# A change to a kernel

A Trainium2 kernel in raw Bass. Each change is traced through the code before it is run; then its result is given, and at the end why.

## The inputs

From the reference program:

~~~python
kernel_name = 'mk_decoder_preln_d1_seqx_r4_7b4e37'
~~~

The reference program's inputs, by name, type and shape:

~~~text
x: float32 [2, 512, 1024]
ctx_4096: float32 [2, 1024, 1024]
L0_attn_Wq: float32 [1024, 4096]
L0_attn_Wk: float32 [1024, 1024]
L0_attn_Wv: float32 [1024, 1024]
L0_attn_Wo: float32 [4096, 1024]
L0_xattn_x1_scale: float32 [1]
L0_xattn_x1_zp: float32 [1]
L0_xattn_x2_scale: float32 [1]
L0_xattn_x2_zp: float32 [1]
L0_ffn_A_w: float32 [512, 1024]
L0_ffn_B_w: float32 [1024, 512]
L0_ffn_Wq_w: float32 [16, 1024]
L0_ffn_keys: float32 [64, 16]
~~~

## The kernel

This version passes the check below. Parts that the changes do not touch are left out, as marked.

~~~python
from contextlib import ExitStack
import numpy as np
import concourse.bass as bass
from concourse import mybir
BACC = {"dynamic_dma_scratch_size": 2048}
P = 128
ALU = mybir.AluOpType
ACT = mybir.ActivationFunctionType
F32 = mybir.dt.float32
F32R = mybir.dt.float32r
BF16 = mybir.dt.bfloat16
HEAD = 128
# ... lines 13 to 49 left out
UNITS = 64
HALVES = 16
SEQ = ("P1", "P6", "P2", "P7", "P5", "P4", "P3")
NARROW_HEADS = ([("q", h) for h in range(4, 16, 2)] + [("k", 4)] + [("q", h) for h in range(16, 26, 2)] + [("k", 6)]
                + [("q", h) for h in range(26, 32, 2)])
NARROW = len(NARROW_HEADS)
JOBS = 7 * NARROW
PLACES = [(1, 1)] + [(u, p) for u in range(2, UNITS)
                     for p in ((0, 1, 2) if u in (3, 5, 8, 12, 16) else (0,) if u in (50, 52, 55) else (0, 1))]
JOB_AT = {pl: j for j, pl in enumerate(PLACES[:JOBS])}
JOB_UNIT = [u for u, p in PLACES[:JOBS]]
LAST_JOB_UNIT = JOB_UNIT[-1]
SHORT = [u for u in range(2, LAST_JOB_UNIT + 1) if (u, 1) not in JOB_AT]
# ... lines 63 to 65 left out
PAIRS = 8
FIRST_STEPS = 2 * PAIRS
STEP_AT = {(u, p): 2 * n + p for n, u in enumerate(range(UNITS + 1 - PAIRS, UNITS + 1)) for p in (0, 1)}
# ... lines 69 to 71 left out
def build(nc, x, ctx_in, Wq, Wk, Wv, Wo, x1s, x1z, x2s, x2z, A_w, B_w, Wr, keys, cos_in, sin_in, out):
    NB, S, D = x.shape
# ... lines 74 to 76 left out
    H = S
# ... lines 78 to 86 left out
    with ExitStack() as whole:
        sb, _ = hold(whole)
        ident = sb("ident", [P, P], F32)
        late = sb("late", [P, 2, P], BF16)
        identb, one = late[:, 0, :], late[:, 1, :]
        pair_kept = late[:].rearrange("p n c -> p (n c)").bitcast(F32)
# ... lines 93 to 100 left out
        banks = whole.enter_context(nc.psum_tensor("banks", [P, 8, 512], F32))
        qk_dram = nc.dram_tensor("qk_dram", [GROUPS * (HPG + 1), NB, P, H], F32, kind="Internal").ap()
        v_dram = nc.dram_tensor("v_dram", [NB * S, GROUPS * HEAD], F32, kind="Internal").ap()
        o_dram = {n: nc.dram_tensor(f"o_{n}", [2 * PAIRS, P, H], F32, kind="Internal").ap()
# ... lines 105 to 112 left out
        with ExitStack() as second:
# ... lines 114 to 128 left out
            n_u = sb2("n_u", [P, 2, H], F32)
# ... lines 130 to 141 left out
            narrow = (nraw, ((hi_a, hi_b), (lo_a, lo_b)), n_u, n_turn, n_sin, n_ta, n_p1)
        with ExitStack() as third:
# ... lines 144 to 146 left out
            w00 = sb3("w00", [P, 2 * PAIRS, H], F32)
# ... lines 148 to 150 left out
            oa = [sb3(f"oa_{n}", [P, 2, 2, H], F32R) for n in ("hi", "lo")]
            p1 = sb3("p1", [P, TPB, H], F32)
            ob = [sb3(f"ob_{n}", [P, 2, 2, H], F32R) for n in ("hi", "lo")]
            oraw = sb3("oraw", [P, 2, 2, H], F32)
            outp = (w00, w11, w10, w01, oa, p1, ob, oraw)
# ... lines 156 to 159 left out
        with ExitStack() as es:
# ... lines 161 to 171 left out
            with ExitStack() as sems:
                attention(nc, hold(es), sems, x_t, Wq, Wk, Wv, Wo, cos_in, sin_in, (x1s, x1z, x2s, x2z),
                          ctx_in.rearrange("b k n -> (b k) n"), qk_dram, v_dram, o_dram, A_w, B_w, pair_kept, proj, heads,
# ... lines 175 to 216 left out
def attention(nc, held, es, x_t, Wq, Wk, Wv, Wo, cos_in, sin_in, quant_in, ctx_rows, qk_dram, v_dram, o_dram,
# ... lines 218 to 225 left out
    nraw, nrings, n_u, n_turn, n_sin, n_ta, n_p1 = narrow
    w00, w11, w10, w01, oa, p1, ob, oraw = outp
# ... lines 228 to 259 left out
    job_done, job_p1, job_read, turn_made = sem("job_done"), sem("job_p1"), sem("job_read"), sem("turn_made")
# ... lines 261 to 263 left out
    o_in = [sem(f"o_in{n}") for n in range(2)]
    fa_hi, fb_hi, fa_lo, fb_lo = sem("fa_hi"), sem("fb_hi"), sem("fa_lo"), sem("fb_lo")
    first_done, first_read = sem("first_done"), sem("first_read")
    oa_hi, ob_hi, oa_lo, ob_lo = sem("oa_hi"), sem("ob_hi"), sem("oa_lo"), sem("ob_lo")
    step_done, out_read, wt_first, wt_sum = sem("step_done"), sem("out_read"), sem("wt_first"), sem("wt_sum")
    Z2, R2 = scal[:, 3:4], calc[:, 1:2]
    def as32(ap):
        return ap.bitcast(F32)
# ... lines 272 to 315 left out
    def jobs_of(u):
        return [JOB_AT[u, p] for p in (0, 1, 2) if (u, p) in JOB_AT]
# ... lines 318 to 322 left out
    def turning_job(u):
        return 7 * panel_of("q", 4 * (u // 8) + u % 4) + 5 + batch_of(u) if u >= 8 else None
    def steps_of(u):
        return [STEP_AT[u, p] for p in (0, 1) if (u, p) in STEP_AT]
    def job_bank(j):
        return banks[:, 6 + j % 2, :]
# ... lines 329 to 338 left out
    def made_half(b, i):
        return (n_u[:, 1, :] if i else n_sin[:]) if b else n_turn[:, i, :]
# ... lines 341 to 347 left out
        k = 4 * (u // 8) + u % 4
        return k // (2 * PAIRS), k % (2 * PAIRS)
    def o_names(u):
        return O_STORES[batch_of(u), o_place(u)[0]]
    def o_count(u):
        return 16 * sum(len(o_names(v)) for v in range(u % 2, u + 1, 2))
    def score_tile(i):
        s, c = SCORE_AT[i]
        return score[:, s, c:c + P * (i + 1)]
    def step_bank(m, t):
        return banks[:, 4 * (m % 2) + t, :]
    def step_banks(m, tp):
        return banks[:, 4 * (m % 2) + 2 * tp:4 * (m % 2) + 2 * tp + 2, :]
    def w01_pair(q):
# ... lines 362 to 367 stand in the diff
    block = es.enter_context(nc.Block())
    @block.sync
    def _(sp):
        def load_w(s, names):
            W, col = (Wk, 0) if s == 0 else (Wq, 0) if s in TURNED else (Wv, s // 2)
            for name in names:
                f0 = col * 512 + int(name[1]) * 256
                k0 = int(name[2]) * 512
                sp.dma_start(quarter(s, name).rearrange("p (k c) -> p k c", k=KH),
                             W[k0:k0 + 512, f0:f0 + 256].rearrange("(k p) c -> p k c", p=P)
                             ).then_inc(w_in[s % 2][QUARTER[name]], 16)
        def store(s, c, fb):
            n = tile_no(s, c, fb)
            i, j = int(c[1]), int(c[2])
# ... lines 382 to 400 left out
        def load_q(u):
            if u >= 2:
                sp.wait_ge(q_lo, u - 1)
            if u >= 8:
                sp.wait_ge(q_kept[batch_of(u)], 64 * (panel_of("q", 4 * (u // 8) + u % 4) + 1))
            sp.dma_start(q_raw[:, u % 2, :], qk_dram[GROUPS + 4 * (u // 8) + u % 4, batch_of(u)]
                         ).then_inc(q_in[u % 2], 16)
# ... lines 408 to 415 left out
        def keep_turned(j):
# ... lines 417 to 420 left out
            sp.wait_ge(turn_made, 2 * e + b + 1)
# ... lines 422 to 425 left out
        def keep_out(u):
# ... lines 427 to 429 left out
            for name in o_names(u):
                sp.dma_start(o_dram[name][o_place(u)[1]], o_st[u % 2][:]).then_inc(o_kept[u % 2], 16)
# ... lines 432 to 436 left out
        def load_wo_early(n):
            which, q = WO_PIECES[n]
            if q == 0:
                sp.wait_ge(job_done, JOBS - (4, 1, 3, 0)[which])
            if which == 0:
                load_wo(w00, 0, 0, w00_in[q // 4], q)
            elif which == 1:
                load_wo(w10, 2 * PAIRS, 0, w10_in[q // 4], q)
            elif which == 2:
                load_wo(w11, 2 * PAIRS, 1, w_in[q // 4][q % 4], q)
            else:
                load_wo(w01, 0, 1, w01_in[q // 4], q)
        def load_first(f):
            if f == 0:
# ... lines 451 to 467 stand in the diff
            if q == 0 and name[0] == "S":
                sp.wait_ge(s_added[name], 16 * {"S1": 3, "S2": 7, "S3": 4, "S4": 10}[name])
            elif q == PAIRS - 2 and name in ("S1", "S2", "S4"):
                sp.wait_ge(s_added[name], 16 * {"S1": 4, "S2": 8, "S4": 12}[name])
# ... lines 472 to 478 stand in the diff
                sp.wait_ge(c_quant, n - 1)
            sp.dma_start(raw[:, n % 2, :], ctx_rows[n * P:(n + 1) * P, :]).then_inc(ctx_in[n % 2], 16)
        for t in range(TPB):
            sp.dma_start(resid[:, t, :], x_t[t]).then_inc(x_in[t], 16)
        load_w(0, ("A00", "A01"))
        for t in range(TPB, TT):
            sp.dma_start(resid[:, t, :], x_t[t]).then_inc(x_in[t], 16)
        load_w(1, ("A00",))
        load_w(0, ("A10", "A11"))
        load_w(1, ("A01", "A10", "A11"))
        sp.dma_start(cos[:], cos_in).then_inc(tables_in, 16)
        sp.dma_start(sin[:], sin_in).then_inc(tables_in, 16)
        for n, v in enumerate(quant_in):
            sp.dma_start(scal[:, n:n + 1], v.rearrange("(a b) -> a b", a=1).to_broadcast([P, 1])).then_inc(scal_in, 16)
        for s, c in BLOCKS:
            if (s, c) == (LASTP, "C10"):
# ... lines 495 to 497 left out
                load_kv(0)
                load_q(0)
                load_q(1)
            if (s, c) == (LASTP, "C01"):
                load_q(2)
            store(s, c, 0)
            store(s, c, 1)
            if s + 2 < PANELS and c == "C10":
                sp.wait_ge(w_lo, AT[s, "P4"] + 1)
                load_w(s + 2, ("A11", "A10"))
            if s + 2 < PANELS and c == "C11":
                sp.wait_ge(w_lo, AT[s, "P3"] + 1)
                load_w(s + 2, ("A00", "A01"))
            if (s, c) == (LASTP, "C10"):
# ... lines 512 to 524 stand in the diff
                keep_turned(JOB_AT[u - 1, 0])
            if tight:
                load_q(u + 2)
            if u == LAST_JOB_UNIT + 1:
                load_first(3)
            if u % 4 == 1 and half_of(u) + 1 < HALVES:
                load_kv(half_of(u) + 1)
# ... lines 532 to 539 stand in the diff
                if (u - 1, p) in JOB_AT:
                    keep_turned(JOB_AT[u - 1, p])
            for f in steps_of(u + 1):
                if f >= 4:
                    load_first(f)
            if u > LAST_JOB_UNIT + 1:
                keep_out(u - 2)
            if u > JOB_UNIT[JOBS - 5]:
                for n in range(early, min(early + 2, EARLY)):
                    load_wo_early(n)
                early = min(early + 2, EARLY)
        load_step(0)
        load_step(1)
        keep_out(UNITS - 2)
        keep_out(UNITS - 1)
        sp.wait_ge(mix_done, UNITS)
        for n in range(early, EARLY):
            load_wo_early(n)
        for s in range(2, STEPS):
# ... lines 559 to 563 left out
            if s == 4 * PAIRS - 4:
                sp.wait_ge(o_kept[0], o_count(UNITS - 2))
# ... lines 566 to 581 left out
    def _(pool):
        link = Links(pool, pool_link)
# ... lines 584 to 589 left out
        def w_low(n):
            s, p = ORDER[n]
            pool.wait_ge(w_hi, n + 1)
            nc.gpsimd.tensor_tensor(wring[:, 1, n % 3, :], factor(s, p), as32(wring[:, 0, n % 3, :]),
# ... lines 594 to 617 left out
        def k_low(h):
            pool.wait_ge(kv_hi, 2 * h + 1)
            nc.gpsimd.tensor_tensor(kT[1][:, h % 2, :], kv_raw[:, 0, :], as32(kT[0][:, h % 2, :]),
                                    ALU.subtract).then_inc(kv_lo, 1)
        def v_low(h):
            pool.wait_ge(kv_hi, 2 * h + 2)
            nc.gpsimd.tensor_tensor(vv[1][:, h % 2, :, :], kv_raw[:, 1, :].rearrange("p (j c) -> p j c", c=HEAD),
                                    as32(vv[0][:, h % 2, :, :]), ALU.subtract).then_inc(kv_lo, 1)
        def q_low(u):
            pool.wait_ge(q_hi, u + 1)
            nc.gpsimd.tensor_tensor(qh[1][:, u % 2, :], q_raw[:, u % 2, :], as32(qh[0][:, u % 2, :]),
                                    ALU.subtract).then_inc(q_lo, 1)
        def narrow_low(j):
            pool.wait_ge(n_hi, j + 1)
            nc.gpsimd.tensor_tensor(split(n_ring(1, j)), n_factor(j), split(as32(n_ring(0, j))), ALU.subtract
# ... lines 633 to 653 left out
        def turn_added(j):
# ... lines 655 to 657 left out
            pool.wait_ge(job_read, 6 * e + j % 7)
            x, y = made_half(b, 0), made_half(b, 1)
            if b:
                nc.gpsimd.tensor_tensor(x, q_made[:, 1, :], x, ALU.subtract)
                nc.gpsimd.tensor_tensor(y, y, q_made[:, 0, :], ALU.add).then_inc(turn_made, 1)
            else:
                nc.gpsimd.tensor_tensor(x, x, q_made[:, 0, :], ALU.subtract)
                nc.gpsimd.tensor_tensor(y, q_made[:, 1, :], y, ALU.add).then_inc(turn_made, 1)
        def accumulate(name, source, g, before):
# ... lines 667 to 669 left out
            nc.gpsimd.dma_start(out=o_dram[name][k:k + 4].rearrange("k p c -> (k p) c"),
                                in_=o_dram[source][k:k + 4].rearrange("k p c -> (k p) c"),
                                accum_op=ALU.add, max_dma_last_dim=8192).then_inc(s_added[name], 16)
        def accumulate_negated(g, n):
            if n == 0:
                for v in (8 * g + 6, 8 * g + 7):
                    pool.wait_ge(o_kept[v % 2], o_count(v))
            if g < 4:
                accumulate(("S4", "S2", "S3")[n], "S1", g, g)
            else:
                accumulate(("S4", "S2", "S1")[n], "N11", g, (4 + 2 * (g - 4) + 1, g, g - 4)[n])
        def accumulate_plain(g):
            for n in (8 * g + 2, 8 * g + 3):
                pool.wait_ge(o_kept[n % 2], o_count(n))
# ... lines 684 to 690 stand in the diff
        w_low(1)
        w_low(2)
        weight_sum(0, "S1")
        w_low(3)
        pool.wait_ge(ln_out_v, 5)
        weight_sum(0, "S3")
        for t in range(TPB):
            t1(t)
        pool.wait_ge(t_sum, 2 * TPB)
        w_low(4)
        for t in range(TPB):
            t4(t)
        weight_sum(0, "S2")
        for n in range(5, len(ORDER)):
# ... lines 705 to 721 left out
        for u in range(UNITS):
            if (u - 1, 0) in JOB_AT and u - 1 < LAST_JOB_UNIT and u % 4 != 3:
                turn_added(JOB_AT[u - 1, 0])
            if u == LAST_JOB_UNIT + 1:
                first_low(1)
            if u >= 1 and u + 1 < UNITS:
# ... lines 728 to 730 left out
            for p in (1, 2):
                if (u - 1, p) in JOB_AT:
                    turn_added(JOB_AT[u - 1, p])
            for j in jobs_of(u + 1)[1:]:
                narrow_low(j)
            if u == LAST_JOB_UNIT:
                first_low(0)
                turn_added(JOBS - 1)
            elif u == LAST_JOB_UNIT + 1:
# ... lines 740 to 744 left out
            if u % 4 == 2:
                if (u, 0) in JOB_AT:
                    turn_added(JOB_AT[u, 0])
# ... lines 748 to 773 left out
    def _(act):
        link = Links(act, act_link)
# ... lines 776 to 793 left out
        def fill_high(f):
            act.wait_ge(fill_turned, f + 1)
            nc.scalar.copy(fill_place(f, 0), fill_bank(f)).then_inc(fill_hi, 1)
        def w_high(n):
# ... lines 798 to 804 left out
            nc.scalar.copy(wring[:, 0, n % 3, :], factor(s, p)).then_inc(w_hi, 1)
        def keep_p1(s, fbs=(0, 1)):
            for fb in fbs:
                act.wait_ge(p_done, done(s, "P1", fb))
                nc.scalar.copy(p1_copy(s, fb), alpha(s, fb)).then_inc(p1_read, 1)
        def k_high(h):
            act.wait_ge(kv_in, 32 * h + 32)
            nc.scalar.copy(kT[0][:, h % 2, :], kv_raw[:, 0, :]).then_inc(kv_hi, 1)
        def v_high(h):
            nc.scalar.copy(vv[0][:, h % 2, :, :], kv_raw[:, 1, :].rearrange("p (j c) -> p j c", c=HEAD)
                           ).then_inc(kv_hi, 1)
        def q_high(u):
# ... lines 817 to 819 left out
            nc.scalar.copy(qh[0][:, u % 2, :], q_raw[:, u % 2, :]).then_inc(q_hi, 1)
        def narrow_high(j):
            e, p = j // 7, SEQ[j % 7]
            if j < 2:
                act.wait_ge(p_done, done(LASTP, "P4", 1))
            elif j < 4:
                act.wait_ge(p_done, done(LASTP, "P5", 1))
            else:
                act.wait_ge(job_done, j - 3)
            if p in ("P1", "P2", "P4"):
                act.wait_ge(n_in[e % 2][int(FACTOR[p][2])], 16 * (e // 2 + 1))
            else:
                act.wait_ge(n_sum, 4 * e + SUMS[{"P6": "S2", "P7": "S3", "P5": "S1", "P3": "S4"}[p]])
            nc.scalar.copy(split(n_ring(0, j)), n_factor(j)).then_inc(n_hi, 1)
        def keep_job(j):
            if SEQ[j % 7] == "P1":
                act.wait_ge(job_done, j + 1)
# ... lines 837 to 852 stand in the diff
                nc.scalar.copy(p1[:, 2 + n, :], banks[:, 6 + n, :]).then_inc(first_read, 1)
        def step_high(s):
            m, q = s // PAIRS, s % PAIRS
            act.wait_ge(o_in[s % 2], 16 * (FIRST_STEPS // 2 + s // 2 + 1))
            if s < 2:
# ... lines 858 to 864 stand in the diff
                act.wait_ge(w_in[q // 4][q % 4], 16 * (PANELS // 2) + 16)
            elif OUT[m] == "P5":
                act.wait_ge(wt_first, q + 1)
            else:
                act.wait_ge(wt_sum, PAIRS * {"P6": 0, "P7": 1, "P4": 2}[OUT[m]] + q + 1)
            nc.scalar.copy(ob[0][:, s % 2, :, :], out_factor(m, q)).then_inc(ob_hi, 1)
        def probs_high(u):
            for c in range(3):
                act.wait_ge(turn_done, 3 * u + c + 1)
                if c == 0 and u > 0:
                    act.wait_ge(mix_done, u)
                nc.scalar.copy(pT[0][:, chunk_at(u, c):chunk_at(u, c) + CHUNK_WIDTH[c]],
                               turned_chunk(turned, mixed, c)).then_inc(pT_hi, 1)
        def exps(u):
# ... lines 879 to 940 left out
        q_high(0)
        v_high(0)
        q_high(1)
        for u in range(UNITS):
            if u > 0:
                probs_high(u - 1)
                for p in (1, 2):
                    if (u - 1, p) in JOB_AT:
                        keep_job(JOB_AT[u - 1, p])
                if u + 1 < UNITS:
                    q_high(u + 1)
            if u == LAST_JOB_UNIT + 1:
                first_high(1)
            if u not in SHORT:
# ... lines 955 to 960 stand in the diff
                    narrow_high(j)
            if u > 0:
# ... lines 963 to 969 stand in the diff
            if (u + 1, 1) in STEP_AT and u > LAST_JOB_UNIT:
                first_high(STEP_AT[u + 1, 1])
            if u % 4 == 2 and half_of(u) + 1 < HALVES:
                k_high(half_of(u) + 1)
                v_high(half_of(u) + 1)
        probs_high(UNITS - 1)
        step_high(0)
        keep_out(UNITS - 1)
        keep_second_pass()
        for s in range(1, STEPS):
            step_high(s)
            n = s - 4 * PAIRS
            if 1 <= n:
                keep_ctx(n - 1)
# ... lines 984 to 993 left out
    def _(dve):
        link = Links(dve, dve_link)
# ... lines 996 to 1008 left out
        def fill_low(f):
            dve.wait_ge(fill_hi, f + 1)
            nc.vector.tensor_tensor(fill_place(f, 1), fill_bank(f), as32(fill_place(f, 0)),
# ... lines 1012 to 1075 left out
            if s in TURNED:
                c01_sum(s, fb)
                c01_turn(s, fb)
            else:
                dve.wait_ge(p_done, done(s, "P3", fb))
                dve.wait_ge(u_read, 4 * s + fb + 1)
                slot_free(n)
                nc.vector.tensor_tensor(qst[slot_of(n)], gamma(s, fb), u_copy(s, 2, fb), ALU.add).then_inc(made, 1)
        def job_turned(b, with_sin, with_cos):
            nc.vector.tensor_tensor(with_sin, b, sin[:], ALU.mult)
            nc.vector.tensor_tensor(with_cos, b, cos[:], ALU.mult).then_inc(job_read, 1)
        def read_begun(u):
            return u in SHORT and (u - 1, 1) in JOB_AT and SEQ[JOB_AT[u - 1, 1] % 7] == "P5"
        def begin_read(j):
            e = j // 7
# ... lines 1091 to 1096 stand in the diff
                return
            dve.wait_ge(job_done, j + 1)
            dve.wait_ge(job_p1, e + 1)
            if p == "P6":
                nc.vector.tensor_tensor(n_u[:, 0, :], b, n_p1[:], ALU.add).then_inc(job_read, 1)
            elif p == "P7":
                if e:
                    dve.wait_ge(q_kept[1], 64 * e)
                nc.vector.tensor_tensor(n_u[:, 1, :], b, n_p1[:], ALU.add).then_inc(job_read, 1)
            elif p == "P2":
                if e:
                    dve.wait_ge(q_kept[0], 64 * e)
                job_turned(b, made_half(0, 1), made_half(0, 0))
            elif p == "P5":
                if not begun:
                    begin_read(j)
                link(nc.vector.tensor_tensor(b, b, n_u[:, 1, :], ALU.add))
                job_turned(b, made_half(1, 0), made_half(1, 1))
            elif p == "P4":
                if e:
                    dve.wait_ge(turn_made, 2 * e)
                else:
                    for n in (2, 3):
                        dve.wait_ge(st[n], 16 * ((TILES - 8) // 4 + 4))
# ... lines 1121 to 1129 stand in the diff
            dve.wait_ge(root_ready, h + 3)
            row_scale_out(nc, lnw, rstd, ts, link)
            link(nc.vector.tensor_scalar(scl[:, 0, ts], rstd[:, ts], calc[:, 0:1], None, ALU.mult))
            link(nc.vector.tensor_tensor(lnw[:, 2, ts], moments[:, ts, 0], scl[:, 0, ts], ALU.mult))
            nc.vector.tensor_scalar(scl[:, 1, ts], lnw[:, 2, ts], -1.0, scal[:, 1:2], ALU.mult,
                                    ALU.add).then_inc(scl_done, 1)
        def probs_low(u):
            for c in range(3):
                sl = slice(chunk_at(u, c), chunk_at(u, c) + CHUNK_WIDTH[c])
                dve.wait_ge(pT_hi, 3 * u + c + 1)
                nc.vector.tensor_tensor(pT[1][:, sl], turned_chunk(turned, mixed, c), as32(pT[0][:, sl]),
                                        ALU.subtract).then_inc(pT_lo, 1)
        def peaks(u):
            for n, i in enumerate(TILE_ORDER):
                w = P * (i + 1)
# ... lines 1145 to 1154 left out
        def normalise(u):
            dve.wait_ge(exp_done, 4 * u + 1)
            nc.vector.reciprocal(inv[:, 3:4], total[:, 3:4]).then_inc(inv_done, 1)
            if read_begun(u):
                begin_read(JOB_AT[u - 1, 1])
# ... lines 1160 to 1162 left out
            dve.wait_ge(o_copied, u)
            dve.wait_ge(mix_done, u + 1)
            link(nc.vector.tensor_copy(pair_kept, turned[:, 1, P:2 * P]))
            nc.vector.tensor_tensor(mixed[:, H - P:H], mixed[:, H - P:H], pair_kept, ALU.add)
            nc.vector.tensor_tensor(o_st[0][:, H - P:H], o_st[0][:, H - P:H], turned[:, 1, 0:P],
                                    ALU.subtract if batch_of(u) else ALU.add).then_inc(pair_added, 1)
        def first_weight_low(f):
            q = f % PAIRS
            dve.wait_ge(fb_hi, f + 1)
            nc.vector.tensor_tensor(ob[1][:, f % 2, :, :], w00[:, 2 * q:2 * q + 2, :], as32(ob[0][:, f % 2, :, :]),
                                    ALU.subtract).then_inc(fb_lo, 1)
        def keep_first_pass():
            dve.wait_ge(first_done, PAIRS)
            for n in range(2):
                nc.vector.tensor_copy(p1[:, n, :], banks[:, 6 + n, :]).then_inc(first_read, 1)
# ... lines 1178 to 1184 stand in the diff
                                    ALU.subtract).then_inc(ob_lo, 1)
        def wt(m, q):
            b00, b10, b11, b01 = (w00[:, 2 * q:2 * q + 2, :], w10[:, 2 * q:2 * q + 2, :], w11[:, 2 * q:2 * q + 2, :],
                                  w01_pair(q))
            if m == 0:
                dve.wait_ge(w01_in[q // 4], 64)
                nc.vector.tensor_tensor(b01, b01, b00, ALU.subtract).then_inc(wt_first, 1)
            elif m == 1:
                dve.wait_ge(wt_first, q + 1)
                nc.vector.tensor_tensor(b11, b11, b01, ALU.subtract).then_inc(wt_sum, 1)
            elif m == 2:
                dve.wait_ge(wt_sum, q + 1)
                nc.vector.tensor_tensor(b00, b11, b00, ALU.subtract).then_inc(wt_sum, 1)
            else:
# ... lines 1199 to 1316 left out
        for u in range(UNITS):
            if u > 0:
# ... lines 1319 to 1321 left out
                if u == LAST_JOB_UNIT + 3:
                    first_weight_low(STEP_AT[u, 1])
                probs_low(u - 1)
            peaks(u)
            if u == 0:
                c11(LASTP, 1)
            if u == 1:
                c01(LASTP, 1)
            if u in SHORT:
                normalise(u)
            if (u - 1, 2) in JOB_AT:
                read_job(JOB_AT[u - 1, 2])
            elif (u - 1, 1) in JOB_AT:
                read_job(JOB_AT[u - 1, 1], read_begun(u))
            if (u, 1) in STEP_AT and u != LAST_JOB_UNIT + 3:
# ... lines 1337 to 1348 stand in the diff
                keep_first_pass()
            if (u + 1, 0) in STEP_AT:
                first_weight_low(STEP_AT[u + 1, 0])
        probs_low(UNITS - 1)
        first_weight_low(FIRST_STEPS - 1)
        for s in range(STEPS):
            m, q = s // PAIRS, s % PAIRS
            step_low(s)
            if 4 <= s < 4 + PAIRS:
                wt(0, s - 4)
            if 1 <= m < 4:
                wt(m, q)
            elif m >= 4:
                quant_ctx(s - 4 * PAIRS)
# ... lines 1363 to 1382 left out
    def _(pe):
# ... lines 1384 to 1507 left out
        def job(j):
# ... lines 1509 to 1512 left out
            elif i < 2:
                pe.wait_ge(job_read, 6 * (e - 1) + 5 + i)
            elif i == 2:
                pe.wait_ge(job_p1, e + 1)
            else:
                pe.wait_ge(job_read, 6 * e + i - 2)
            opens = p in ("P1", "P6", "P5", "P3")
            for k in range(KH):
                for n, (a, c) in enumerate(PASSES):
                    ins = nc.tensor.matmul(job_bank(j), n_ring(a, j)[:, k * P:(k + 1) * P], xc[:, XI[p], c, k, :],
                                           start=(opens and k == 0 and n == 0), stop=(k == KH - 1 and n == 2),
                                           skip_group_check=True)
            ins.then_inc(job_done, 1)
        def first_step(f):
            q = f % PAIRS
            pe.wait_ge(fa_lo, f + 1)
            pe.wait_ge(fb_lo, f + 1)
            if f == 0:
                pe.wait_ge(job_read, 6 * NARROW)
            if f == PAIRS:
                pe.wait_ge(first_read, 2)
            for k in range(2):
                for n in range(2):
                    for i, (a, c) in enumerate(PASSES):
                        ins = nc.tensor.matmul(banks[:, 6 + n, :], oa[a][:, f % 2, k, n * P:(n + 1) * P],
                                               ob[c][:, f % 2, k, :], start=(q == 0 and k == 0 and i == 0),
                                               stop=(q == PAIRS - 1 and k == 1 and i == 2), skip_group_check=True)
            ins.then_inc(first_done, 1)
        def place(u, n):
            if (u, n) in JOB_AT:
                job(JOB_AT[u, n])
            if (u, n) in STEP_AT:
                first_step(STEP_AT[u, n])
        def step(s):
# ... lines 1547 to 1549 left out
            if s == 0:
                pe.wait_ge(pT_lo, 3 * UNITS)
                pe.wait_ge(masked_done, 4 * UNITS)
            if s == PAIRS:
                pe.wait_ge(o_copied, UNITS)
# ... lines 1555 to 1557 left out
            for k in range(2):
                for t in range(TPB):
                    for i, (a, c) in enumerate(PASSES):
                        ins = nc.tensor.matmul(step_bank(m, t), oa[a][:, s % 2, k, t * P:(t + 1) * P],
                                               ob[c][:, s % 2, k, :], start=(q == 0 and k == 0 and i == 0),
# ... lines 1563 to 1585 left out
        product(0, "P5", (0,))
        fills(range(26, 28))
        product(0, "P5", (1,))
        for s, p in ORDER[5:-2]:
            product(s, p)
        product(LASTP, "P5", (0,))
        for u in range(UNITS):
            scores(u)
            if u == 0:
                product(LASTP, "P5", (1,))
                product(LASTP, "P3", (0,))
            if u == 1:
                product(LASTP, "P3", (1,))
            place(u - 1, 2)
            place(u, 0)
# ... lines 1601 to 1608 stand in the diff
            step(s)
        pe.wait_ge(out_read, 10)
        pe.wait_ge(one_made, 1)
def ln_bank(score, turned, n):
    b = score[:, n % 4, :] if n % 4 < 3 else turned[:, 0, :]
    return b.rearrange("p (k c) -> p k c", c=P)
def turned_chunk(turned, mixed, c):
    return turned[:, c, :] if c < 2 else mixed[:, 0:256]
def mix_and_experts(nc, held, es, out_t, Wr, keys, bT, resid, ident, identb, stats, moments, rstd, lnw, mean_rstd,
                    scal, calc, scl, one, raw, a_rows, b_rows, q2, ctx_pairs, q1, row_sum, banks, KT, TT, TPB, H):
    sb, sem = held
    D = KT * P
    N = EXPERTS * RANK
    NT = N // P
    NB = TT // TPB
# ... lines 1624 to 1738 left out
    def _(act):
# ... lines 1740 to 1750 left out
        def copy_turned(t):
            act.wait_ge(q_turned, t + 1)
            if t == 2:
                act.wait_ge(p_done, PB["mul", 2 * (t - 2) + 1] + 1)
            nc.scalar.copy(q1T[:, t % 2, :, :], qb).then_inc(q_copied, 1)
        def high(kind, f):
            act.wait_ge(f_turned, LB[kind, f] + 1)
            if kind == "x" and f >= 2:
                act.wait_ge(z_done, f // 2)
            if kind == "z" and f >= 1:
                act.wait_ge(p_done, PB["out", 2 * f - 1] + 1)
            if kind == "k":
                nc.scalar.copy(keysT[:], filled(kind, f)[0:ROUTER, 0, 0:EXPERTS]).then_inc(f_hi, 1)
            else:
                nc.scalar.copy(target(kind, f)[0], filled(kind, f)).then_inc(f_hi, 1)
        def read_product(t):
            for half in range(2):
                m = 2 * t + half
                act.wait_ge(p_done, PB["mul", m] + 1)
                act.wait_ge(row_done, t + 1)
                if m >= 2:
                    act.wait_ge(m_added, m - 1)
                nc.scalar.activation(part[:, half, :], pb[PB["mul", m] % 2], ACT.Identity,
                                     bias=rowterm[:, t:t + 1], scale=S12).then_inc(m_read, 1)
# ... lines 1775 to 1788 left out
            act.wait_ge(peak_done, t + 1)
            nc.scalar.activation(weight[:, 0, :], seen[:], ACT.Exp, bias=peak[:, 0:1]).then_inc(exp_done, 1)
        def highs(kind, fills):
            for f in fills:
                high(kind, f)
        column_term(0)
        column_term(1)
        copy_turned(0)
        column_term(2)
        column_term(3)
        highs("a", range(2))
        copy_turned(1)
        high("a", 2)
        scale_tile(2)
# ... lines 1803 to 1817 stand in the diff
        root(1)
        highs("b", range(2, 4))
        read_product(2)
        normalise(1)
        highs("b", range(4, 6))
        exponentials(0)
        highs("x", (2, 3))
        high("z", 0)
        root(2)
        normalise(2)
        highs("b", range(6, 8))
        read_product(3)
        scale_tile(4)
        exponentials(1)
        highs("x", (4, 5))
        read_product(4)
        root(3)
        high("z", 1)
        normalise(3)
        scale_tile(5)
        for i in range(2, TT):
# ... lines 1839 to 1842 left out
            if 2 < i < TT - AHEAD:
                read_product(i + AHEAD)
            if i > 2:
                high("z", i - 1)
# ... lines 1847 to 1855 left out
        high("z", TT - 1)
    @block.vector
    def _(dve):
        link = Links(dve, dve_link)
# ... lines 1860 to 1872 left out
        def quantise(t):
            if t >= 2:
                dve.wait_ge(v_scaled, t - 1)
            if t >= 2:
                if t - 2 < BY_PE:
                    dve.wait_ge(q_turned, t - 1)
                else:
                    dve.wait_ge(q_moved, 16 * (t - 1 - BY_PE))
            round_rows(nc, v1[:, t % 2, :], q1[:, t % 2, :], row_sum[:, t:t + 1], link).then_inc(v_quant, 1)
        def low(kind, f):
            dve.wait_ge(f_hi, LB[kind, f] + 1)
            if kind == "k":
                dve.wait_ge(f_lo, LB[kind, f])
                dve.sem_inc(f_lo, 1)
                return
            h, l = target(kind, f)
            nc.vector.tensor_tensor(l, filled(kind, f), h.bitcast(F32), ALU.subtract).then_inc(f_lo, 1)
        def row_term(t):
            if t >= 1:
                dve.wait_ge(v_quant, t)
            nc.vector.tensor_scalar(rowterm[:, t:t + 1], row_sum[:, t:t + 1], ROW, None, ALU.mult).then_inc(row_done, 1)
# ... lines 1894 to 1899 left out
        def product_stats(t):
            dve.wait_ge(m_added, 2 * t + 2)
            row_stats(nc, resid, stats, moments, t, link)
            row_scale_in(nc, moments, lnw, slice(t, t + 1), var3)
# ... lines 1904 to 1930 left out
            ins.then_inc(z_gated, 1)
        def add_out(t, half):
            sl = slice(half * 512, half * 512 + 512)
            n = PB["out", 2 * t + half]
            dve.wait_ge(p_done, n + 1)
            nc.vector.tensor_tensor(resid[:, t, sl], pb[n % 2], resid[:, t, sl], ALU.add).then_inc(o_added, 1)
        def lows(kind, fills):
            for f in fills:
                low(kind, f)
        for n in (1, 0):
            ts = slice(TPB + 2 * n, TPB + 2 * n + 2)
            nc.vector.tensor_tensor(resid[:, ts, 0:512], resid[:, ts, 0:512], banks[:, 4 + 2 * n:6 + 2 * n, :],
                                    ALU.subtract).then_inc(last_read, 1)
        quantise(1)
# ... lines 1945 to 1958 stand in the diff
                                ALU.subtract).then_inc(mT_lo, 1)
        lows("a", range(6, 8))
        lows("x", range(2))
        late_stats(TPB + 1)
        add_product(1)
        product_stats(1)
        row_term(2)
        lows("b", range(2))
        scale_of(1)
        quantise(3)
        lows("b", range(2, 4))
        add_product(2)
        lows("b", range(4, 6))
        gate(0)
        lows("x", (2, 3))
        product_stats(2)
        low("z", 0)
        scale_of(2)
        row_term(3)
# ... lines 1978 to 1980 left out
        quantise(4)
        row_term(4)
# ... lines 1983 to 1986 left out
        product_stats(3)
# ... lines 1988 to 1990 left out
        low("z", 1)
        for i in range(2, TT):
            if 2 < i < TT - AHEAD:
                add_product(i + AHEAD)
            if i > 2:
                low("z", i - 1)
            if i == 3:
                late_scale(1)
            if i + AHEAD < TT:
                product_stats(i + AHEAD)
            if i + 3 < TT:
                quantise(i + 3)
                row_term(i + 3)
# ... lines 2004 to 2012 left out
        low("z", TT - 1)
# ... lines 2014 to 2016 left out
    def _(pe):
# ... lines 2018 to 2023 left out
        def turn_fill(kind, f):
            b = filled(kind, f)
            if kind == "a" and f < 2:
                pe.wait_ge(last_read, 2)
            if kind == "z":
                if f == 0:
                    pe.wait_ge(q_copied, BY_PE)
            elif IN_LB[kind, f] >= 3:
                pe.wait_ge(f_lo, LB[in_lb[IN_LB[kind, f] - 3]] + 1)
            if kind == "x":
                if f % 2 == 0:
                    pe.wait_ge(n_done, f // 2 + 1)
                blocks = [(b[:, k, :], norm[:, (4 * (f % 2) + k) * P:(4 * (f % 2) + k + 1) * P]) for k in range(4)]
            elif kind == "a":
                blocks = [(b[:, k, :], a_rows[:, f // 2, (4 * (f % 2) + k) * P:(4 * (f % 2) + k + 1) * P])
                          for k in range(4)]
            elif kind == "b":
                blocks = [(b[:, j, :], b_rows[:, f, j * P:(j + 1) * P]) for j in range(NT)]
            elif kind == "k":
                pe.wait_ge(k_in, 16)
                blocks = [(b[0:ROUTER, 0, 0:EXPERTS], kraw[:])]
            else:
                pe.wait_ge(z_gated, f + 1)
                blocks = [(b[:, j, :], zg[:, j * P:(j + 1) * P]) for j in range(NT)]
            for dst, src in blocks:
                rows = src.shape[0]
                ins = nc.tensor.transpose(dst, src, ident[0:rows, 0:rows])
            ins.then_inc(f_turned, 1)
        def turn_quantised(t):
            if t == 0:
                pe.wait_ge(last_read, 1)
            if t >= 1:
                pe.wait_ge(v_quant, t)
                pe.wait_ge(q_copied, t)
            for k in range(KT):
                ins = nc.tensor.transpose(qb[:, k, :], q1[:, t % 2, k * P:(k + 1) * P], identb[:])
            ins.then_inc(q_turned, 1)
# ... lines 2061 to 2125 left out
        def turn_fills(kind, fills):
            for f in fills:
                turn_fill(kind, f)
        def column_sum(n):
            for k in range(KT // 2):
                ins = nc.tensor.matmul(banks[:, n, :], one[:],
                                       ctx_pairs[:, (n // 2) * (KT // 2) + k, (n % 2) * 512:(n % 2) * 512 + 512],
                                       start=(k == 0), stop=(k == KT // 2 - 1))
            ins.then_inc(sum_done, 1)
        column_sum(0)
        column_sum(1)
        turn_quantised(0)
        column_sum(2)
        column_sum(3)
        turn_fills("a", range(2))
        turn_quantised(1)
        turn_fill("a", 2)
# ... lines 2143 to 2154 stand in the diff
                multiply(i + AHEAD)
            if i == 0:
                turn_fills("b", range(2))
            if i >= 1:
                turn_fill("z", i - 1)
            hidden(i, range(0, KT // 2))
            if i == 0:
                turn_fills("b", range(2, 4))
            if i == 1:
                turn_fills("b", range(6, 8))
            hidden(i, range(KT // 2, KT))
            if i == 0:
                turn_fills("b", range(4, 6))
            if i + 1 < TT:
                turn_fills("x", (2 * i + 2, 2 * i + 3))
# ... lines 2170 to 2173 left out
        turn_fill("z", TT - 1)
# ... lines 2175 to 2198 left out
~~~

## The check

Each version is built for the chip and then run in the instruction-level simulator with its race detector on. The run must end, and the outputs must be finite and agree with the reference within bounds. A version can fail by a data race, a semaphore race, a deadlock, NaN or inf, wrong values, a read of memory that it has not written, or a refusal by the build. The simulator fills memory that was never written with NaN and refuses most reads of bytes that still belong to an earlier tile.

## Change 1, to the kernel above

~~~diff
--- before.py
+++ after.py
@@ -362,6 +362,10 @@
         return w01[:, 2 * q:2 * q + 2, :]
     def w_pair(m, q):
         return {"P2": w10, "P3": w11, "P6": w11, "P7": w00, "P4": w10}[OUT[m]][:, 2 * q:2 * q + 2, :]
+    def first_rows(f):
+        return oraw[:, 0, :, (f % 2) * 256:(f % 2) * 256 + 256]
+    def step_rows(s):
+        return oraw[:, (s + 1) % 2, :, :]
     def out_factor(m, q):
         return w01_pair(q) if OUT[m] == "P5" else w_pair(m, q)
     STEPS = PAIRS * len(OUT)
@@ -451,17 +455,19 @@
                 for n in (26, 27):
                     sp.wait_ge(o_kept[n % 2], o_count(n))
             if f < 2:
-                sp.wait_ge(job_read, 6 * NARROW - 1 + f)
+                sp.wait_ge(job_read, 6 * NARROW - 1)
             if f >= 2:
                 sp.wait_ge(fa_lo, f - 1)
             q, half = f % PAIRS, f // PAIRS
-            sp.dma_start(oraw[:, f % 2, :, 0:256],
+            sp.dma_start(first_rows(f),
                          o_dram["A00"][2 * q:2 * q + 2, :, half * 256:half * 256 + 256].rearrange("k p c -> p k c")
                          ).then_inc(o_in[f % 2], 16)
         def load_step(s):
             m, q = s // PAIRS, s % PAIRS
-            if s < 2:
-                sp.wait_ge(fa_lo, FIRST_STEPS - 1 + s)
+            if s == 0:
+                sp.wait_ge(job_read, 6 * NARROW)
+            elif s == 1:
+                sp.wait_ge(fa_lo, FIRST_STEPS)
             else:
                 sp.wait_ge(oa_lo, s - 1)
             name = {"P2": "A01", "P3": "S4", "P6": "S2", "P7": "S3", "P5": "S1", "P4": "N11"}[OUT[m]]
@@ -472,7 +478,7 @@
             elif q == 0:
                 for n in ((58, 59) if name == "A01" else (62, 63)):
                     sp.wait_ge(o_kept[n % 2], o_count(n))
-            sp.dma_start(oraw[:, s % 2, :, :], o_dram[name][2 * q:2 * q + 2].rearrange("k p c -> p k c")
+            sp.dma_start(step_rows(s), o_dram[name][2 * q:2 * q + 2].rearrange("k p c -> p k c")
                          ).then_inc(o_in[s % 2], 16)
         def load_ctx(n):
             if n >= 2:
@@ -512,13 +518,17 @@
                 sp.wait_ge(w_lo, len(ORDER))
                 load_narrow(0)
                 load_narrow(1)
+        def whole_early(v):
+            return 4 <= v < 8 or 8 <= v < UNITS and (v - 4, 0) in JOB_AT and turning_job(v) <= JOB_AT[v - 4, 0]
         early = 0
         for u in range(1, UNITS):
-            tight = u + 2 < UNITS and (u - 1, 0) in JOB_AT and JOB_AT[u - 1, 0] == turning_job(u + 2)
-            if u + 2 < UNITS and not tight:
+            late = u + 2 < UNITS and not whole_early(u + 2)
+            tight = late and (u - 1, 0) in JOB_AT and JOB_AT[u - 1, 0] == turning_job(u + 2)
+            if late and not tight:
                 load_q(u + 2)
             if u == LAST_JOB_UNIT:
                 load_first(0)
+                load_first(1)
             if u == LAST_JOB_UNIT + 1:
                 load_first(2)
             if (u - 1, 0) in JOB_AT:
@@ -532,8 +542,8 @@
             for j in jobs_of(u):
                 if j % 7 == 6 and j // 7 + 2 < NARROW:
                     load_narrow(j // 7 + 2)
-            if u == LAST_JOB_UNIT:
-                load_first(1)
+            if whole_early(u + 3):
+                load_q(u + 3)
             if 2 <= u <= LAST_JOB_UNIT + 1:
                 keep_out(u - 2)
             for p in (1, 2):
@@ -684,7 +694,7 @@
             accumulate("S4", "A01", g, 4 + 2 * (g - 4))
         def first_low(f):
             pool.wait_ge(fa_hi, f + 1)
-            nc.gpsimd.tensor_tensor(oa[1][:, f % 2, :, 0:256], oraw[:, f % 2, :, 0:256],
+            nc.gpsimd.tensor_tensor(oa[1][:, f % 2, :, 0:256], first_rows(f),
                                     as32(oa[0][:, f % 2, :, 0:256]), ALU.subtract).then_inc(fa_lo, 1)
         pool.wait_ge(ln_out_v, 3)
         w_low(0)
@@ -837,16 +847,19 @@
                 nc.scalar.copy(n_p1[:], job_bank(j)).then_inc(job_p1, 1)
         def first_high(f):
             q = f % PAIRS
-            act.wait_ge(o_in[f % 2], 16 * (f // 2 + 1))
             if f == 0:
                 act.wait_ge(job_done, JOBS)
             if f == 1:
                 act.wait_ge(q_kept[0], 64 * NARROW)
             if f >= 2:
                 act.wait_ge(first_done, f - 1)
-            nc.scalar.copy(oa[0][:, f % 2, :, 0:256], oraw[:, f % 2, :, 0:256]).then_inc(fa_hi, 1)
             act.wait_ge(w00_in[q // 4], 64)
-            nc.scalar.copy(ob[0][:, f % 2, :, :], w00[:, 2 * q:2 * q + 2, :]).then_inc(fb_hi, 1)
+            if f == 0:
+                nc.scalar.copy(ob[0][:, f % 2, :, :], w00[:, 2 * q:2 * q + 2, :]).then_inc(fb_hi, 1)
+            act.wait_ge(o_in[f % 2], 16 * (f // 2 + 1))
+            nc.scalar.copy(oa[0][:, f % 2, :, 0:256], first_rows(f)).then_inc(fa_hi, 1)
+            if f:
+                nc.scalar.copy(ob[0][:, f % 2, :, :], w00[:, 2 * q:2 * q + 2, :]).then_inc(fb_hi, 1)
         def keep_second_pass():
             act.wait_ge(first_done, FIRST_STEPS)
             for n in range(2):
@@ -858,7 +871,7 @@
                 act.wait_ge(first_done, FIRST_STEPS - 1 + s)
             else:
                 act.wait_ge(step_done, s - 1)
-            nc.scalar.copy(oa[0][:, s % 2, :, :], oraw[:, s % 2, :, :]).then_inc(oa_hi, 1)
+            nc.scalar.copy(oa[0][:, s % 2, :, :], step_rows(s)).then_inc(oa_hi, 1)
             if m == 0:
                 act.wait_ge(w10_in[q // 4], 64)
             elif m == 1:
@@ -955,6 +968,8 @@
                 for j in jobs_of(u + 1)[:1]:
                     narrow_high(j)
             exps(u)
+            if u == UNITS - 1:
+                first_high(STEP_AT[UNITS, 0])
             normalise_wide(u)
             if u in SHORT:
                 for j in jobs_of(u + 1)[:1]:
@@ -963,7 +978,7 @@
                 keep_out(u - 1)
             for j in jobs_of(u + 1)[1:]:
                 narrow_high(j)
-            if (u + 1, 0) in STEP_AT:
+            if (u + 1, 0) in STEP_AT and u + 1 < UNITS:
                 first_high(STEP_AT[u + 1, 0])
             if (u, 0) in JOB_AT:
                 keep_job(JOB_AT[u, 0])
@@ -1091,6 +1106,12 @@
             dve.wait_ge(job_done, j + 1)
             dve.wait_ge(job_read, 6 * e + 3)
             nc.vector.tensor_tensor(n_u[:, 0, :], job_bank(j), n_u[:, 0, :], ALU.add)
+        def begin_last(j):
+            e, b = j // 7, job_bank(j)
+            dve.wait_ge(job_done, j + 1)
+            dve.wait_ge(job_read, 6 * e + 4)
+            dve.wait_ge(turn_made, 2 * e + 1)
+            nc.vector.tensor_tensor(b, b, n_u[:, 0, :], ALU.add)
         def read_job(j, begun=False):
             e, p, b = j // 7, SEQ[j % 7], job_bank(j)
             if p == "P1":
@@ -1121,9 +1142,8 @@
                 link(nc.vector.tensor_tensor(b, b, n_p1[:], ALU.add))
                 job_turned(b, q_made[:, 0, :], q_made[:, 1, :])
             else:
-                dve.wait_ge(job_read, 6 * e + 4)
-                dve.wait_ge(turn_made, 2 * e + 1)
-                link(nc.vector.tensor_tensor(b, b, n_u[:, 0, :], ALU.add))
+                if not begun:
+                    begin_last(j)
                 job_turned(b, q_made[:, 0, :], q_made[:, 1, :])
         def quant_rows(h):
             ts = slice(h * TPB, (h + 1) * TPB)
@@ -1178,7 +1198,7 @@
         def step_low(s):
             m, q = s // PAIRS, s % PAIRS
             dve.wait_ge(oa_hi, s + 1)
-            nc.vector.tensor_tensor(oa[1][:, s % 2, :, :], oraw[:, s % 2, :, :], as32(oa[0][:, s % 2, :, :]),
+            nc.vector.tensor_tensor(oa[1][:, s % 2, :, :], step_rows(s), as32(oa[0][:, s % 2, :, :]),
                                     ALU.subtract).then_inc(oa_lo, 1)
             dve.wait_ge(ob_hi, s + 1)
             nc.vector.tensor_tensor(ob[1][:, s % 2, :, :], out_factor(m, q), as32(ob[0][:, s % 2, :, :]),
@@ -1337,12 +1357,14 @@
                 first_weight_low(STEP_AT[u, 1])
             if u not in SHORT:
                 normalise(u)
+            if u == LAST_JOB_UNIT:
+                begin_last(JOBS - 1)
             if 0 < u <= PAIRED and u % 2 == 0:
                 add_pair(u - 1)
             if u == 0:
                 c01(LASTP, 0)
             if (u, 0) in JOB_AT:
-                read_job(JOB_AT[u, 0])
+                read_job(JOB_AT[u, 0], u == LAST_JOB_UNIT)
             if (u, 2) in JOB_AT:
                 read_job(JOB_AT[u, 1])
             if (u, 1) in STEP_AT and STEP_AT[u, 1] == PAIRS - 1:
@@ -1601,8 +1623,9 @@
             if u > 0:
                 mix(u - 1)
             place(u, 1)
+            if u == UNITS - 1:
+                place(UNITS, 0)
             turn_probs(u)
-        place(UNITS, 0)
         place(UNITS, 1)
         mix(UNITS - 1)
         for s in range(STEPS):
@@ -1803,15 +1826,15 @@
         read_product(0)
         high("a", 3)
         high("k", 0)
+        high("a", 4)
+        copy_turned(2)
         scale_tile(3)
         root(0)
+        read_product(1)
         normalise(0)
-        high("a", 4)
-        read_product(1)
         act.wait_ge(mT_done, 1)
         nc.scalar.copy(mT[0], mb.rearrange("p (k e) -> p k e", e=EXPERTS)).then_inc(mT_hi, 1)
         highs("a", range(5, 8))
-        copy_turned(2)
         highs("x", range(2))
         highs("b", range(2))
         late_root(0)
@@ -1945,14 +1968,14 @@
         row_term(0)
         late_stats(TPB)
         lows("a", range(3))
+        quantise(2)
+        row_term(1)
         add_product(0)
-        product_stats(0)
         low("a", 3)
         low("k", 0)
+        product_stats(0)
+        low("a", 4)
         scale_of(0)
-        row_term(1)
-        quantise(2)
-        low("a", 4)
         low("a", 5)
         dve.wait_ge(mT_hi, 1)
         nc.vector.tensor_tensor(mT[1], mb.rearrange("p (k e) -> p k e", e=EXPERTS), mT[0].bitcast(F32),
@@ -2143,12 +2166,11 @@
         multiply(0)
         turn_fill("a", 3)
         turn_fill("k", 0)
+        turn_fill("a", 4)
+        turn_quantised(2)
         multiply(1)
-        turn_fill("a", 4)
         router_matrix()
-        turn_fills("a", range(5, 7))
-        turn_quantised(2)
-        turn_fill("a", 7)
+        turn_fills("a", range(5, 8))
         turn_fills("x", range(2))
         for i in range(TT):
             if i + AHEAD < TT:
~~~

### Trace

1. Hunks in order.
- `first_rows(f)`: `oraw[:,0]`, half selected by f%2. `step_rows(s)`: `oraw[:,(s+1)%2]`.
- `load_first`: both early loads wait `job_read` 6*NARROW-1. `load_step(0)` waits `job_read` 6*NARROW, and `load_step(1)` waits `fa_lo` 16.
- SP unit loop: `whole_early(v)`, some `load_q` calls moved one unit earlier, and `load_first(1)` moved up.
- Pool `first_low`, ACT `first_high` and `step_high`, DVE `step_low`: new operand names. `first_high(0)` copies `ob` first.
- ACT `first_high(14)` before `normalise_wide(63)`. PE `place(64, 0)` before `turn_probs(63)`.
- DVE: new `begin_last(j)`. The P3 branch of `read_job` calls it, and job 111 gets it early.
- Second phase: ACT, DVE and PE reorder `a4`, quantised tile 2, `read_product(1)`, `row_term(1)` and `product_stats(0)`.

2. Job table. NARROW = 6+1+5+1+3 = 16, so JOBS = 112. PLACES through unit 49 gives 1 + 96 + 5 = 102 jobs. Unit 50 has one (103), 51 two (105), 52 one (106), 53 and 54 four (110), 55 one (111), so job 111 sits at (56,0). LAST_JOB_UNIT = 56, and 111 % 7 = 6 is "P3". `begin_last(JOBS - 1)` and `read_job(JOB_AT[56, 0], True)` therefore name the same job.

3. `oraw` slots. f=0 writes slot 0 columns 0:256 and f=1 writes slot 0 columns 256:512, which are disjoint. f=2 reuses the first half behind `fa_lo` 1, and `first_low(0)` waits `fa_hi` 1, so both readers are done. Step 0 writes slot 1, no longer used by first steps. Its wait `job_read` 96 covers whatever the old slot-1 load (96) protected. Step 1 writes all of slot 0 behind `fa_lo` 16, after f=14 and f=15. Step 2 writes slot 1 behind `oa_lo` 1, issued by `step_low(0)`, which reads slot 1. This holds. Shapes: `[P, 2, 256]` and `[P, 2, 512]`, as before.

4. Semaphore counts for `o_in`. Steps still alternate `o_in[s % 2]`, eight firsts each. Can step 0's DMA share `o_in[0]` with an in-flight f=14? `load_step(0)` now waits only `job_read` 96, already reached, whereas it used to wait `fa_lo` 15. SP issues f=14 in unit 63, then step 0 after it with only the A01 `o_kept` wait between them. ACT waits `o_in[0] >= 128` for f=14 while step 0's increments may be running. Two DMAs on one semaphore can let a partial mix meet the wait. `load_first(15)` precedes it and waits `fa_lo` 14, which proves f=13 only. In `load_step(0)`, the name is A01 and q == 0, so the printed wait is `o_kept` for units 58 and 59, which says nothing of f=14. OUT itself is in omitted lines, but for N11, or S names behind their sums, the waits do not name f=14 either. This is a real suspicion of type C: f=14's fill of `o_in[0]` to 128 can be met by step 0's early engine increments.

5. Does anything else order f=14 ahead of step 0? f=14 is STEP_AT (64,0), loaded by `for f in steps_of(u + 1)` at u=63, which yields 14 and 15. Then `keep_out(61)`, perhaps some Wo loads, then `load_step(0)`. `load_first(15)` needs `fa_lo` 14, i.e. f=13's low. None waits on `o_in[0]`. Lines in `keep_out` are omitted, but its unit-61 store depends on unit 61's copy. This stays open as a possible second fault.

6. `begin_last` from its first use. At job 6 (e=0, p="P3"), `begun` is false, so `begin_last(6)` runs: `wait_ge(job_done, 7)`, `wait_ge(job_read, 4)`, `wait_ge(turn_made, 1)`, then `nc.vector.tensor_tensor(b, b, n_u[:, 0, :], ALU.add)`. The old line was `link(nc.vector.tensor_tensor(...))`; the new one has neither `link` nor `then_inc`. Directly behind it, `job_turned` issues `tensor_tensor(with_sin, b, sin[:], ALU.mult)`, which reads the PSUM bank just written. No wait stands between them.

7. Might queue order on DVE be enough? The Trainium skill's VectorE page says the DRAIN does not make a same-engine read-after-write safe and that a semaphore removes the staleness; in one measured case the writer's last columns were read stale. Do the siblings agree? P5 has `link(nc.vector.tensor_tensor(b, b, n_u[:, 1, :], ALU.add))` before `job_turned`, and P4 has `link(...n_p1...)` before it. `quant_rows` links each dependent step. The body of `Links` is omitted, but it takes a semaphore `dve_link` and in these places wraps the producers read next.

8. `begin_read` also lacks a link, but writes `n_u[:, 0, :]`, which the P3 job reads only after `job_read` 6e+4, an increment from a later DVE instruction. `begin_last` has no such later wait: its own waits precede the add. A middle trip, job 55 (e=7), does the same. For job 111, called early at unit 56, `normalise(56)` runs before it; between `begin_last` and `read_job` only `add_pair`, if u <= PAIRED, may stand. The other fifteen P3 jobs have nothing between.

9. `load_q`. At u=1, unit 3 is late and unit 4 comes through `whole_early(4)`; at u=2, unit 4 is skipped and 5 is loaded. Each v is loaded once in order. The wait `q_lo` v-1 protects slot v%2. For the v >= 8 that `whole_early` takes, the turning job is at or before JOB_AT[v-4, 0], whose `keep_turned` SP has issued at u=v-3. No cycle.

10. PE `first_step(14)` before `turn_probs(63)` needs `fa_lo` 15 and `fb_lo` 15. ACT supplies the highs before `normalise_wide(63)`. DVE's `first_weight_low(14)` ends its unit 63 after `normalise(63)`, needing only exponentials. The Pool position is omitted. No printed cycle.

11. Second phase. `copy_turned(2)` waits for mul index 1, part of `multiply(0)`, which PE issued earlier. `turn_quantised(2)` needs `v_quant` 2 and `q_copied` 2, both earlier. `read_product(1)` needs `row_done` 2, and `row_term(1)` is now earlier. Fill order is still a3, k0, a4. No loop seen.

12. Ranking. The unlinked add is met at job 6, on every schedule: DVE writes a PSUM bank and its next instruction reads it with nothing ordering the pair. The `o_in[0]` overlap comes far later, near unit 63. The forecast is a data race in the job bank.

Verdict before the run: it fails with a data race (chance of passing: 4 in 100).

### Result

The version failed with a data race.

~~~text
RaceCondition: Single-core race (core 0)
READ(banks) without proper synchronization with prior op WRITE(banks) which is DVE instruction #279, but this READ is only synchronized with DVE instructions through #276.
Prior Instruction I-5399 : DVE TensorTensor wait:S[turn_made]>=1 out=[dt.float32@banks_set+3072:[[4096, 128], [1, 512]]] in=[dt.float32@banks_set+3072:[[4096, 128], [1, 512]], dt.float32@n_u_set:[[1024, 128], [1, 512]]] op=AluOpType.add 
Current Instruction I-5400 : DVE TensorTensor out=[dt.float32@q_made_set:[[1024, 128], [1, 512]]] in=[dt.float32@banks_set+3072:[[4096, 128], [1, 512]], dt.float32@sin_set:[[512, 128], [1, 512]]] op=AluOpType.mult 
~~~

## Trying a fix

Steps 6 and 7 found it: I-5399 is the add in `begin_last`, I-5400 the `sin` multiply of `job_turned`, ordered on DVE only through #276, short of #279. The add needs `link` back. The `o_in[0]` overlap of step 4 is closed too, by waiting for its 128 before step 0's load.

~~~diff
--- before.py
+++ after.py
@@ -467,4 +467,5 @@
             if s == 0:
                 sp.wait_ge(job_read, 6 * NARROW)
+                sp.wait_ge(o_in[0], 16 * (FIRST_STEPS // 2))
             elif s == 1:
                 sp.wait_ge(fa_lo, FIRST_STEPS)
@@ -1112,5 +1113,5 @@
             dve.wait_ge(job_read, 6 * e + 4)
             dve.wait_ge(turn_made, 2 * e + 1)
-            nc.vector.tensor_tensor(b, b, n_u[:, 0, :], ALU.add)
+            link(nc.vector.tensor_tensor(b, b, n_u[:, 0, :], ALU.add))
         def read_job(j, begun=False):
             e, p, b = j // 7, SEQ[j % 7], job_bank(j)
~~~

`link` orders each P3 add before its multiplies, early call included, as in the P5 and P4 branches. The SP wait places step 0's increments after the 128 that `first_high(14)` counts; all eight even loads are already issued, so it adds no cycle. The main risk is a fault hidden behind the first, in left-out lines: the memory under the `oraw` half loaded earlier, or the Pool order near unit 63. Chance of passing: 87 in 100.

The patched version passed the check.

The run confirms the patched version as a whole; it was not run on a chip. The restored `link` cures the reported race. The SP wait for 128 closes the `o_in[0]` overlap by reading the code, but neither hunk was run alone, so its need is not proven. It gives up the overlap of step 0's load with the f=14 load. The rest of the change stays, and the printed code shows no other place to mend.

## Why change 1 failed

The Trainium skill's VectorE page states the rule that decides the case: the DRAIN between two Vector instructions does not make a same-engine read-after-write safe. Before the change the add stood inside `link(...)` in the P3 branch of `read_job`. The body of `Links` is not printed, so that it supplies the order is likely, and the pass agrees.

A chip may be exposed too. The page measured stale tails on trn2 between consecutive Vector instructions. This exact case of 512 fp32 columns in PSUM was not run.

The trace in hindsight. The forecast before the run was right. Steps 6 and 7 decided it and hold. One phrase of step 4 is false: it puts "only the A01 `o_kept` wait between them", yet `load_first(15)`, with its `fa_lo` 14 wait, and `keep_out(61)` also stand between f=14 and step 0, as steps 4 and 5 go on to say. The suspicion does not depend on it.

The result settles for the check the doubt whether queue order on DVE is enough; it is not.

The first run did not report the second fault of steps 4 and 5. Load f=14 (target 128) and step 0 (target 144) share `o_in[0]`, and `load_first(15)` proves only f=13. An increment that a wait did not count is safe when ordered after that wait or after the increments it counted. The patched version supplies the second order: SP waits for 128 before it issues step 0. That the check would have failed without this wait was not run.

Step 4 leaves OUT open. Step 5 rests partly on the left-out waits of `keep_out`, and step 10 on unseen Pool lines.

To carry over. When a Vector instruction is moved into a helper, check that a link or semaphore still orders it before the next Vector instruction that reads its output, on every path that calls the helper. When a DMA's wait is weakened, check that its increments still come after the increments that an earlier wait on its semaphore counts, or after that wait itself.
